# A change to a kernel

A Trainium2 kernel in raw Bass. Each change is traced through the code before it is run; then its result is given, and at the end why.

## The inputs

From the reference program:

~~~python
kernel_name = 'mk_lm_tower_d2_tok_ids768_r4_c98f64'
~~~

The reference program's inputs, by name, type and shape:

~~~text
x: int32 [8, 256]
mask_BS_i1_0: int32 [8, 256]
L0_tok_emb_word: float32 [8000, 192]
L0_tok_emb_pos: float32 [1024, 192]
L0_tok_emb_ln_s: float32 [192]
L0_tok_emb_ln_b: float32 [192]
L0_tok_Wq: float32 [4, 192, 192]
L0_tok_bq: float32 [4, 192]
L0_tok_Wk: float32 [4, 192, 192]
L0_tok_bk: float32 [4, 192]
L0_tok_Wv: float32 [4, 192, 192]
L0_tok_bv: float32 [4, 192]
L0_tok_Wo: float32 [4, 192, 192]
L0_tok_bo: float32 [4, 192]
L0_tok_ln1_s: float32 [4, 192]
L0_tok_ln1_b: float32 [4, 192]
L0_tok_W1: float32 [4, 192, 768]
L0_tok_b1: float32 [4, 768]
L0_tok_W2: float32 [4, 768, 192]
L0_tok_b2: float32 [4, 192]
L0_tok_ln2_s: float32 [4, 192]
L0_tok_ln2_b: float32 [4, 192]
L0_attn_W_qkv: float32 [192, 576]
L0_attn_W_proj: float32 [192, 192]
L0_attn_b_proj: float32 [192]
L0_attn_temp: float32 [8, 1, 1]
L0_ffn_Wg: float32 [192, 4]
L0_ffn_bg: float32 [4]
L0_ffn_W1: float32 [4, 192, 768]
L0_ffn_b1: float32 [4, 768]
L0_ffn_W2: float32 [4, 768, 192]
L0_ffn_b2: float32 [4, 192]
L1_attn_Wqkv: float32 [192, 576]
L1_attn_Wproj: float32 [192, 192]
L1_attn_bproj: float32 [192]
L1_ffn_W1: float32 [8, 768, 192]
L1_ffn_b1: float32 [8, 768]
L1_ffn_W2: float32 [8, 192, 768]
L1_ffn_b2: float32 [8, 192]
L1_ffn_Wr1: float32 [192, 192]
L1_ffn_br1: float32 [192]
L1_ffn_Wr2: float32 [8, 192]
L1_ffn_br2: float32 [8]
~~~

## The kernel

This version passes the check below. Parts that the changes do not touch are left out, as marked.

~~~python
from contextlib import ExitStack
import numpy as np
import concourse.bass as bass
from concourse import mybir
ALU = mybir.AluOpType
ACT = mybir.ActivationFunctionType
F32, F32R = mybir.dt.float32, mybir.dt.float32r
F16, BF16, I32 = mybir.dt.float16, mybir.dt.bfloat16, mybir.dt.int32
U32 = mybir.dt.uint32
AX = mybir.AxisListType
P = 128
B, S, D, FF = 8, 256, 192, 768
NT = B * S // P
NG, GT = 4, 4
GW = GT * P
D2 = D - P
LAYERS, HEADS, DH, WIN = 4, 12, 16, 64
FC = FF // P
VOCAB = 8000
SEG = 960
# ... lines 21 to 24 left out
PROBS = 6
XC_H, XC_D = 8, 24
SLOT = 256
EXPERTS, PICKS = (4, 8), (1, 2)
TILES = tuple((NT * P * k + e * (SLOT - 1)) // SLOT for e, k in zip(EXPERTS, PICKS))
SUBS = tuple(2 * n for n in TILES)
class Sig:
    AHEAD = 32
    def __init__(self, ctx, nc, name, per=0, base=None):
        self.sem, self.per = ctx.enter_context(nc.semaphore(name)), per
        self.base = self.AHEAD if base is None else base
    def start(self, eng):
        eng.sem_inc(self.sem, self.base)
    def at(self, turn, n):
        return self.base + turn * self.per + n
class Chain:
    def __init__(self, ctx, nc, eng, name, alone=None):
        self.alone = alone
        self.eng, self.sem, self.n, self.turn, self.stride, self.base = (
            eng, ctx.enter_context(nc.semaphore(name)), 0, 0, 0, 0)
    def mark(self, ins):
        ins.then_inc(self.sem, 1)
        self.n += 1
        return self.n
    def done(self, n):
        self.eng.wait_ge(self.sem, self.base + self.turn * self.stride + n)
        if self.alone:
            self.alone(self.eng)
    def link(self, ins):
        self.done(self.mark(ins))
    def enter(self, turn, stride):
        self.base, self.n, self.turn, self.stride = self.base + self.n, 0, turn, stride
    def round_up(self):
        assert 0 < self.n < self.stride, self.n
        self.done(self.n)
        self.eng.sem_inc(self.sem, self.stride - self.n)
    def leave(self, turns):
        self.base, self.n, self.turn, self.stride = self.base + turns * self.stride, 0, 0, 0
def build_tower(nc, a, out, stop=None):
    ctx = ExitStack()
    with ctx:
        def sb(name, shape, dt=F32):
            return ctx.enter_context(nc.sbuf_tensor(name, shape, dt))
        def sig(name, per=0, base=None):
            return Sig(ctx, nc, name, per, base)
        ident = sb("ident", [P, P])
        ident16 = ident[:, :].bitcast(BF16)
# ... lines 72 to 77 left out
        xn = sb("xn", [P, NT, 256])
        hb = sb("hb", [P, NT, D])
# ... lines 80 to 84 left out
        vf = sb("vf", [P, 4, D])
        vr = sb("vr", [P, 2, D])
        v3 = sb("v3", [P, 2, GT, HEADS, 3, DH], BF16)
        prob = sb("prob", [P, 2, PROBS, 2 * P])
        pth = sb("pth", [P, 3, 4 * P], F16)
        ptl = sb("ptl", [P, 2, 4 * P], F16)
        mask = sb("mask", [P, NT, D], BF16)
# ... lines 92 to 100 left out
        wa = [sb(f"wa_{n}", [P, SEG], F32R) for n in ("hi", "lo", "second", "second_lo")]
        wb = [sb(f"wb_{n}", [P, SEG], F32R) for n in ("hi", "lo", "second", "second_lo")]
        w2 = [sb(f"w2_{j}", [P, FC, D]) for j in range(2)]
        fbuf = sb("fbuf", [P, 4, GW])
        bqk = sb("bqk", [P, 6])
        b1 = [sb(f"b1_{j}", [P, FC]) for j in range(2)]
        row_bv, row_bo = sb("row_bv", [P, D]), sb("row_bo", [P, D])
        row_b2 = [sb(f"row_b2_{j}", [P, D]) for j in range(2)]
# ... lines 109 to 126 left out
        prefer = sb("prefer", [P, 8])
        flat = lambda tile, dims: tile.rearrange(dims)
# ... lines 129 to 134 stand in the diff
        def part(n, dt=F32, dims=None, **sizes):
            nonlocal table
# ... lines 137 to 142 stand in the diff
        d_slot = part(23)
# ... lines 144 to 155 stand in the diff
        d_who_i = part(23, I32)
        d_free = part(46)
        put_at, get_at = part(46, U32), part(46, U32)
        gt = [qf[:, 0, j * 8 * NT:(j + 1) * 8 * NT].rearrange("p (t n) -> p t n", n=8) for j in range(3)]
        gm = [qf[:, 0, (24 + j) * NT:(25 + j) * NT] for j in range(3)]
# ... lines 161 to 164 left out
        bank = [ctx.enter_context(nc.psum_tensor(f"bank{i}", [P, 512], F32)) for i in range(8)]
        BX, BS, BM, BT, BV, BU, BY = [0, 1], [0, 1, 2], [3, 4, 5], [4, 5], [6, 7], [2, 3], [4, 5, 6, 7]
        BO = [2, 3, 4, 5]
        L = LAYERS
# ... lines 169 to 174 left out
        mask_in, mask_ok = sig("mask_in", base=0), sig("mask_ok", base=0)
# ... lines 176 to 183 left out
        xt_done = sig("xt_done", per=3 * NT)
        xh_ready = sig("xh_ready", per=3 * NT)
        xx_ready = sig("xx_ready", per=3 * NT)
# ... lines 187 to 208 left out
        xn_ready = sig("xn_ready")
# ... lines 210 to 212 left out
        xc_s_ready, xc_e_ready, xc_p_ready = sig("xc_s_ready"), sig("xc_e_ready"), sig("xc_p_ready")
        xc_k_ready, xc_kt_done = sig("xc_k_ready"), sig("xc_kt_done")
# ... lines 215 to 220 stand in the diff
        aux_in = sig("aux_in", base=0)
        seg_q_in, seg_q_ready = sig("att1_segment_in", base=0), sig("att1_segment_ready")
# ... lines 223 to 231 left out
        lane_ready = sig("lane_ready", per=2, base=0)
        slots_done = sig("slots_done", per=1, base=0)
# ... lines 234 to 241 stand in the diff
        e_hi_ready = sig("e_hi_ready", base=0)
        e_lo_ready = sig("e_lo_ready", base=0)
        e_u_done = sig("e_u_done", base=0)
# ... lines 245 to 254 stand in the diff
        def pe_transpose(pe, it, k, t, src, ready, turn, n):
            pe.wait_ge(ready.sem, ready.at(turn, n))
            pe.wait_ge(xx_ready.sem, xx_ready.at(it, k * NT + t - 1))
            for c in range(2):
                last = nc.tensor.transpose(bank[BX[t % 2]][:, c * P:c * P + P],
                                           src[:, t, c * P:c * P + P], ident[:, :])
            last.then_inc(xt_done.sem, 1)
        def pe_features(o, w, c0, g):
            tk, c = slice(g * GW, g * GW + GW), slice(c0, c0 + P)
            hi, lo, second, second_lo = w
# ... lines 265 to 269 left out
        def pe_tokens(o, w, c0, n, t):
            tk, c = slice(t * P, t * P + P), slice(c0, c0 + n)
            hi, lo, second, second_lo = w
            nc.tensor.matmul(o, xx[:, 0, tk], hi[:, c], start=True, stop=False)
            nc.tensor.matmul(o, xx[:, 0, tk], lo[:, c], start=False, stop=False)
            nc.tensor.matmul(o, xx[:, 2, tk], hi[:, c], start=False, stop=False)
            nc.tensor.matmul(o, xx[:, 1, tk], second[:, c], start=False, stop=False)
            return nc.tensor.matmul(o, xx[:, 1, tk], second_lo[:, c], start=False, stop=True)
# ... lines 278 to 306 left out
        def next_projection(p):
            g, k = p // PAIRS_G + 1, p % PAIRS_G
            if g < NG and k % 2 == 1 and k < 20:
                return g, k // 2
            return None
        def pe_scores(pe, it, u, banded):
# ... lines 313 to 320 left out
                             start=True, stop=False)
            nc.tensor.matmul(o, q, kl[r:r + 32, g % 2, hd // 4, s0 + ks.start:s0 + ks.stop],
# ... lines 323 to 330 stand in the diff
                for c in range(2):
                    last = nc.tensor.transpose(bank[BT[p % 2]][:, (2 * e + c) * P:(2 * e + c) * P + P],
                                               prob[:, qt, hd % PROBS, c * P:c * P + P], ident[:, :])
# ... lines 334 to 351 left out
        def pe_attention(pe, it, banded, w, before):
# ... lines 353 to 356 left out
            pe.wait_ge(xx_ready.sem, xx_ready.at(*before["xx"](NT)))
# ... lines 358 to 370 left out
        def pe_out(pe, it, w, c0, g, xt):
            for t in range(GT * g, GT * g + GT):
                pe.wait_ge(xx_ready.sem, xx_ready.at(*xt(t)))
                pe.wait_ge(o_read.sem, o_read.at(it, t - 3))
                pe_tokens(bank[BO[t % 4]][:, 0:D], w, c0, D, t).then_inc(o_done.sem, 1)
        def pe_hidden(pe, it, k, w, w2, sigs, before):
            u_done, f_ready, y_done, y_read = sigs
            for n in range(NG * FC + 2):
                if n in before:
                    before[n]()
                if n < NG * FC:
                    g, c = n // FC, n % FC
                    if c == 0 and k is not None:
                        pe.wait_ge(xx_ready.sem, xx_ready.at(it, k * NT + GT * (g + 1)))
# ... lines 385 to 395 left out
        def act_split(act, it, k, t):
            act.wait_ge(xt_done.sem, xt_done.at(it, k * NT + t + 1))
            nc.scalar.activation(xx[:, 0:2, t * P:t * P + P],
                                 bank[BX[t % 2]][:, 0:2 * P].rearrange("p (a n) -> p a n", a=2),
                                 ACT.Copy).then_inc(xh_ready.sem, 1)
        def act_qk(act, it, g, i, banded):
# ... lines 402 to 406 left out
            if banded:
                nc.scalar.activation(qf[:, n % 2, :], o, ACT.Identity, bias=bqk[:, i:i + 1])
                nc.scalar.activation(hi, o, ACT.Identity, bias=bqk[:, i:i + 1]).then_inc(qf_ready.sem, 1)
            else:
                sc = DH ** -0.5 if i < 3 else 1.0
                nc.scalar.activation(qf[:, n % 2, :], o, ACT.Copy, scale=sc)
                nc.scalar.activation(hi, o, ACT.Copy, scale=sc).then_inc(qf_ready.sem, 1)
        def act_exp(act, it, u, banded):
# ... lines 415 to 424 left out
            nc.scalar.activation(prob[:, qt, hd % PROBS, c0:c0 + n], scores_at(u, n), ACT.Exp,
                                 bias=neg_max[:, tile_no % 2, hd:hd + 1], scale=-1.0 if banded else 1.0,
                                 accum_out=row_sum[:, tile_no % 2, hd:hd + 1]).then_inc(exp_done.sem, 1)
            if hd == HEADS - 1 and banded:
                nc.scalar.activation(pad_exp[:, tile_no % 2, :], neg_max[:, tile_no % 2, :], ACT.Exp,
                                     bias=lo_rows_q4[:, :]).then_inc(pad_ready.sem, 1)
        def act_hi(act, it, p):
            act.wait_ge(t_done.sem, t_done.at(it, p + 1))
            act.wait_ge(pv_done.sem, pv_done.at(it, p - 2))
            nc.scalar.activation(pth[:, p % 3, :], bank[BT[p % 2]][:, :], ACT.Copy).then_inc(hi_ready.sem, 1)
# ... lines 435 to 554 left out
        def dve_residual(dve, ch, it, half, g, hb_n=None):
# ... lines 556 to 585 left out
        def dve_norm_in(dve, ch, it, half, turn):
            for g in range(NG + 1):
                if g < NG:
                    dve_stats(dve, ch, it, half, g, None)
                if g:
                    dve_normalise(dve, ch, it, half * NG + g, g - 1)
            if turn is not None:
                for t in range(NT):
                    dve_split(dve, it, turn, t)
# ... lines 595 to 621 left out
        def pool_weights(ch, w, c1, c0=0):
# ... lines 623 to 650 left out
        def pe_xc_front(pe, b):
            for i in range(2):
                t = 2 * b + i
                pe.wait_ge(xc_qk_ready.sem, xc_qk_ready.at(0, 2 * (b - 1) + i + 1))
                pe_tokens(bank[3 + i][:, 0:2 * D], wa, 0, 2 * D, t).then_inc(xc_qk_done.sem, 1)
# ... lines 656 to 708 left out
        def act_xc_front(act, b):
            for i in range(2):
# ... lines 711 to 713 left out
                nc.scalar.activation(qkt(b, i), bank[3 + i][:, 0:2 * D], ACT.Copy).then_inc(xc_qk_ready.sem, 1)
# ... lines 715 to 718 left out
        def act_xc_exp(act, b):
            act.wait_ge(xc_s_ready.sem, xc_s_ready.at(0, b + 1))
            act.wait_ge(xc_p_ready.sem, xc_p_ready.at(0, b))
            for s in range(2):
                last = nc.scalar.activation(xc_s[0:96, 1, s, :], xc_s[0:96, 0, s, :], ACT.Exp,
                                            bias=xc_small[0:96, 1, s:s + 1],
# ... lines 725 to 769 left out
        def dve_first(ch, dst, src, n):
            bc = lambda m: m[:, :].unsqueeze(2).to_broadcast([P, NT, n])
            ch.link(nc.vector.tensor_reduce(gm[0][:, :], src, AX.X, ALU.max))
            ch.link(nc.vector.tensor_tensor(gt[1][:, :, 0:n], src, bc(gm[0]), ALU.is_equal))
            ch.link(nc.vector.tensor_tensor(gt[1][:, :, 0:n], gt[1][:, :, 0:n],
# ... lines 775 to 781 stand in the diff
        lanes = prob_16[:, 0:2 * NT * P].rearrange("p (b n) -> p b n", n=P)
        columns = lambda m: prob_16[:, 2 * NT * P:2 * NT * P + NT * PICKS[m] * SUBS[m]]\
# ... lines 784 to 789 stand in the diff
            for g in range(NG):
                tg = slice(GT * g, GT * g + GT)
                sp.wait_ge(xn_ready.sem, xn_ready.at(0, (2 * m + 1) * NT + GT * (g + 1)))
                sp.dma_start(x[:, tg, :], xn[:, tg, :]).then_inc(rows_out.sem, 16)
        def sp_tiles(sp, m):
            seg, w2n, b1n, b2n = names[m]
            sp.wait_ge(who_ready.sem, who_ready.at(m, 1))
            for i, G in enumerate(span(m)):
# ... lines 798 to 800 left out
                    sp.wait_ge(rows_out.sem, rows_out.at(m, 16 * 4))
                if G >= 2:
# ... lines 803 to 825 stand in the diff
            alone(pool)
            nc.gpsimd.tensor_tensor(seqs(m), columns(m), d_seq[:, 0:n].unsqueeze(2).to_broadcast([P, n, SUBS[m]]),
                                    ALU.mult).then_inc(seq_ready.sem, 1)
        def pool_tiles(pool, m, between):
            first, end = span(m)[0], span(m)[-1] + 1
            def get(G, s):
# ... lines 832 to 834 left out
                pool.indirect_dma_start(out=rows_in[:, 2 * (G % 2) + s, :], out_offset=None, in_=x_rows,
                                        in_offset=bass.IndirectOffsetOnAxis(ap=get_at[:, i:i + 1], axis=0))\
# ... lines 837 to 848 stand in the diff
                get(G, 0)
                get(G, 1)
            for G in range(first, end + 1):
# ... lines 852 to 857 stand in the diff
                    between(pool)
        def pe_places(pe, m):
# ... lines 860 to 878 left out
        def pe_tiles(pe, m):
# ... lines 880 to 889 left out
            def up(n):
                G, c = n // FC, n % FC
                hi, lo, second, second_lo = (wa, wb)[G % 2]
                tk, o, w = slice(SLOT * (G % 2), SLOT * (G % 2) + SLOT), bank[BU[n % 2]][:, 0:SLOT], slice(c * P, c * P + P)
# ... lines 894 to 896 left out
                if n >= 2:
                    pe.wait_ge(e_f_ready.sem, n - 1)
                nc.tensor.matmul(o, hi[:, w], xx[:, 0, tk], start=True, stop=False)
                nc.tensor.matmul(o, hi[:, w], xx[:, 2, tk], start=False, stop=False)
                nc.tensor.matmul(o, lo[:, w], xx[:, 0, tk], start=False, stop=False)
                nc.tensor.matmul(o, second[:, w], xx[:, 1, tk], start=False, stop=False)
                nc.tensor.matmul(o, second_lo[:, w], xx[:, 1, tk], start=False, stop=True).then_inc(e_u_done.sem, 1)
            def down(n):
# ... lines 905 to 916 stand in the diff
                if n < FC * end:
                    up(n)
                if n - 2 >= FC * first:
# ... lines 920 to 922 left out
        def act_tiles(act, m, func):
            first, end = span(m)[0], span(m)[-1] + 1
            def high(G, i):
                if i == 0:
                    act.wait_ge(e_raw_in[G % 2].sem, 16 * (G // 2 + 1))
                    if G >= 2:
                        act.wait_ge(e_u_done.sem, FC * (G - 1))
                nc.scalar.activation((wa, wb)[G % 2][2 * i][:, 0:FF], raw_e[G % 2][:, i, :], ACT.Copy)\
                    .then_inc(e_hi_ready.sem, 1)
            def split(G):
                for s in range(2):
                    tk = slice(SLOT * (G % 2) + s * P, SLOT * (G % 2) + s * P + P)
                    act.wait_ge(e_turned.sem, 2 * G + s + 1)
                    nc.scalar.activation(xx[:, 0:2, tk], bank[BX[s]][:, 0:2 * P].rearrange("p (a n) -> p a n", a=2),
                                         ACT.Copy).then_inc(e_high_ready.sem, 1)
            high(first, 0)
            high(first, 1)
            split(first)
# ... lines 941 to 952 stand in the diff
                    if c == 4:
                        split(G + 1)
        def dve_tiles(dve, m):
            first, end = span(m)[0], span(m)[-1] + 1
            def low(G, i):
                dve.wait_ge(e_hi_ready.sem, 2 * G + i + 1)
                rows = slice(0, P if i == 0 else D2)
                hi, lo, second, second_lo = (wa, wb)[G % 2]
# ... lines 961 to 963 left out
            def split(G):
                for s in range(2):
                    tk, ps = slice(SLOT * (G % 2) + s * P, SLOT * (G % 2) + s * P + P), bank[BX[s]]
                    dve.wait_ge(e_high_ready.sem, 2 * G + s + 1)
                    nc.vector.tensor_tensor(xx[:, 2, tk], ps[:, 0:P], xx[:, 0, tk].bitcast(F32), ALU.subtract)
                    nc.vector.scalar_tensor_tensor(xx[:, 1, tk], in0=xx[:, 1, tk].bitcast(F32), scalar=lo_rows[:, :],
                                                   in1=ps[:, P:2 * P], op0=ALU.mult, op1=ALU.add)\
# ... lines 971 to 982 stand in the diff
            for G in range(first, end):
# ... lines 984 to 991 left out
        def dve_places(dve, ch, m, firsts):
# ... lines 993 to 1001 left out
            dve.sem_inc(chosen_ready.sem, 1)
# ... lines 1003 to 1019 left out
            ch.link(v.tensor_tensor(place, before[:, 0:NT, :],
                                    d_first[:, 0:e].unsqueeze(1).to_broadcast([P, NT, e]), ALU.add))
            for i in range(k):
                ch.link(v.tensor_tensor(mine, firsts[i], place, ALU.mult))
                ch.link(v.tensor_reduce(d_pos[:, i * NT:i * NT + NT], mine, AX.X, ALU.add))
# ... lines 1025 to 1030 stand in the diff
                .then_inc(column_ready.sem, 1)
            for i in range(2):
                at = slice(i * b // 2, (i + 1) * b // 2)
                v.tensor_tensor(lanes[:, at, :], lane.unsqueeze(1).to_broadcast([P, b // 2, P]),
# ... lines 1035 to 1044 left out
            dve.sem_inc(slots_ready.sem, 1)
        @block.sync
        def _(sp):
# ... lines 1048 to 1050 left out
            for k, src in enumerate(("L0_tok_emb_ln_s", "L0_tok_emb_ln_b")):
                dst = (ln_s, ln_b)[k]
                sp.dma_start(dst[:, 1, :], a[src].unsqueeze(0).to_broadcast([P, D])).then_inc(const_in.sem, 16)
            sp.dma_start(hb[:, 0:2, :], a["L0_tok_emb_pos"]).then_inc(const_in.sem, 16)
# ... lines 1055 to 1057 left out
            sp.dma_start(hb[:, 4:6, :], a["window"]).then_inc(mask_in.sem, 16)
            def load_x(it):
                sp.dma_start(raw[:, :, :], a["seg_a"][it, :, :, :]).then_inc(rows_x.sem, 16)
                sp.dma_start(row_bv[:, :], a["bv"][it, :, :].to_broadcast([P, D])).then_inc(rows_x.sem, 16)
                sp.dma_start(bqk[:, :], a["bqk"][it, :, :]).then_inc(rows_x.sem, 16)
            load_x(0)
            sp.dma_start(row_bo[:, :], a["bo"][0, :, :].to_broadcast([P, D])).then_inc(rows_bo.sem, 16)
            with sp.Fori(0, L) as it:
                sp.wait_ge(wa_ready.sem, wa_ready.at(it, 1))
                sp.wait_ge(h_ready.sem, h_ready.at(it, 0))
                sp.dma_start(raw[:, :, :], a["seg_b"][it, :, :, :]).then_inc(rows_y.sem, 16)
                sp.dma_start(w2[0][:, :, :], a["w2"][it, :, :, :]).then_inc(rows_y.sem, 16)
                sp.dma_start(b1[0][:, :], a["b1"][it, :, :]).then_inc(rows_y.sem, 16)
                for dst, src in ((row_b2[0][:, :], "b2"), (ln_s[:, 0, :], "ln1_s"), (ln_b[:, 0, :], "ln1_b"),
                                 (ln_s[:, 1, :], "ln2_s"), (ln_b[:, 1, :], "ln2_b")):
                    sp.dma_start(dst, a[src][it, :, :].to_broadcast([P, D])).then_inc(rows_y.sem, 16)
                sp.wait_ge(hb_ready.sem, hb_ready.at(it, 0))
                sp.dma_start(row_bo[:, :], a["bo"][it + 1, :, :].to_broadcast([P, D])).then_inc(rows_bo.sem, 16)
# ... lines 1076 to 1082 left out
            for dst, src in ((xc_temp[:, :], "xc_temp"), (xc_mask[:, :, :], "xc_mask"), (xc_wp[:, :, :], "xc_wp"),
                             (prefer[:, :], "prefer"), (br1[:, :], "br1"), (wr2[:, :, :], "wr2"),
                             (row_bg[:, :], "bg"), (row_br2[:, :], "br2")):
                if src in ("bg", "br2"):
                    src = a[src].unsqueeze(0).to_broadcast([P, dst.shape[1]])
                else:
                    src = a[src]
                sp.dma_start(dst, src).then_inc(aux_in.sem, 16)
            sp.dma_start(d_lists, a["lists"]).then_inc(lists_in.sem, 16)
            sp.dma_start(raw[:, 0, 0:3 * P], a["lists_16"]).then_inc(lists_in.sem, 16)
            sp_rows(sp, 0)
            sp_tiles(sp, 0)
            sp.wait_ge(lists_ok.sem, 1)
# ... lines 1096 to 1101 left out
            sp.dma_start(row_bo[:, :], a["bproj"].unsqueeze(0).to_broadcast([P, D])).then_inc(rows_bo.sem, 16)
# ... lines 1103 to 1107 left out
            if stop is None:
                o = out.rearrange("(t p) d -> p t d", p=P)
                for g in range(NG):
                    tg = slice(GT * g, GT * g + GT)
                    sp.wait_ge(sum_ready.sem, sum_ready.at(0, g + 2))
                    sp.dma_start(o[:, tg, :], h[:, tg, 0:D]).then_inc(out_done.sem, 16)
# ... lines 1114 to 1119 left out
        def _(pool):
# ... lines 1121 to 1125 left out
            nc.gpsimd.memset(prob[:, 1, :, 0:WIN], 0.0).then_inc(zeroed.sem, 1)
            pool.wait_ge(zeroed.sem, 1)
            pool.wait_ge(tok_ok.sem, 1)
            for t in range(NT):
                pool.indirect_dma_start(out=h[:, t, 0:D], out_offset=None, in_=a["L0_tok_emb_word"],
                                        in_offset=bass.IndirectOffsetOnAxis(ap=toku[:, t:t + 1], axis=0))\
                    .then_inc(gathered.sem, 16)
            pool.wait_ge(rows_x.sem, 48)
            pool_weights(ch, wa, SEG).then_inc(wa_ready.sem, 1)
            pool.wait_ge(rows_bo.sem, 16)
            for g in range(NG + 1):
                if g < NG:
                    pool_rstd(pool, ch, 0, g + 1 - NG, g, 1e-12)
                if g:
                    if g == 1:
                        pool.wait_ge(mask_ok.sem, 1)
                    pool_hb(pool, 0, -NT, g - 1, row_bo)
            with pool.Fori(0, L) as it:
# ... lines 1144 to 1153 left out
                pool_weights(ch, wa, SEG).then_inc(wa_ready.sem, 1)
# ... lines 1155 to 1184 left out
            def next_weights(pool):
                pool.wait_ge(seg_q_in.sem, seg_q_in.at(0, 16))
                pool.wait_ge(e_u_done.sem, FC * (TILES[0] - 1))
# ... lines 1188 to 1190 left out
            pool.wait_ge(e_u_done.sem, FC * TILES[0])
            pool_weights(ch, wa, D).then_inc(seg_q_ready.sem, 1)
            pool.wait_ge(rows_bo.sem, rows_bo.at(L + 1, 16))
            pool.wait_ge(sum_ready.sem, sum_ready.at(0, 1))
            for t in range(NT):
                nc.gpsimd.tensor_tensor(hb[:, t, :], h[:, t, 0:D], row_bo[:, :], ALU.add).then_inc(hb_ready.sem, 1)
# ... lines 1197 to 1208 left out
        def _(act):
# ... lines 1210 to 1219 left out
            for t in range(NT):
                act_split(act, L, 0, t)
            for b in range(B + 1):
                if b < B:
                    act_xc_front(act, b)
# ... lines 1225 to 1232 stand in the diff
            act_attention(act, L, False, beside(lambda t: act_split(act, L, 2, t)))
            for t in range(NT):
                act_split(act, L + 1, 0, t)
            for t in range(NT):
                act_split(act, L + 1, 1, t)
            for g in range(NG):
                for s in range(2):
# ... lines 1240 to 1242 left out
                    nc.scalar.activation(fbuf[0:m, 2 * (g % 2) + s, :], bank[BU[s]][0:m, :], ACT.Relu,
                                         bias=br1[0:m, s:s + 1]).then_inc(r_ready.sem, 1)
            act.wait_ge(g2_max.sem, g2_max.at(0, 1))
            nc.scalar.activation(gm[2][:, :], gm[2][:, :], ACT.Exp).then_inc(g2_exp.sem, 1)
            act_tiles(act, 1, ACT.Relu)
        @block.vector
        def _(dve):
# ... lines 1250 to 1254 left out
            nc.vector.memset(wb[3][D2:P, :].bitcast(F32), 0.0).then_inc(padded.sem, 1)
# ... lines 1256 to 1277 left out
            dve.sem_inc(mask_ok.sem, 1)
# ... lines 1279 to 1310 left out
            for b in range(B + 1):
# ... lines 1312 to 1314 left out
                    dve_xc_logits(dve, ch, b)
# ... lines 1316 to 1331 stand in the diff
            dve_norm_in(dve, ch, L + 1, 0, None)
            for t in range(GT):
# ... lines 1334 to 1351 left out
            nc.vector.tensor_tensor(gm[2][:, :], gm[0][:, :], gm[2][:, :], ALU.subtract).then_inc(g2_max.sem, 1)
            dve_places(dve, ch, 1, (gate[:, :, :], gt[2][:, :, :]))
            dve_tiles(dve, 1)
            dve.wait_ge(g2_exp.sem, g2_exp.at(0, 1))
# ... lines 1356 to 1368 stand in the diff
        @block.tensor
        def _(pe):
            for s in (xt_done, proj_done, s_done, t_done, pv_done, o_done, u_done, y_done, xc_qk_done, xc_v_done,
# ... lines 1372 to 1376 left out
            with pe.Fori(0, L) as it:
# ... lines 1378 to 1380 left out
                pe.wait_ge(xx_ready.sem, xx_ready.at(it, GT))
# ... lines 1382 to 1399 left out
            pe.wait_ge(xx_ready.sem, xx_ready.at(L, NT))
            pe.wait_ge(aux_in.sem, 16 * 8)
            pe.wait_ge(zeroed.sem, 2)
            for b in range(B + 1):
                if b < B:
                    pe_xc_front(pe, b)
                    pe_xc_gram(pe, b)
                if b:
# ... lines 1408 to 1418 stand in the diff
            for t in range(GT):
                pe_transpose(pe, L, 2, t, xn, xn_ready, 0, 2 * NT + t + 1)
            pe.wait_ge(seg_q_ready.sem, seg_q_ready.at(0, 1))
            pe.wait_ge(xx_ready.sem, xx_ready.at(L, 2 * NT + GT))
# ... lines 1423 to 1434 left out
            pe.wait_ge(xx_ready.sem, xx_ready.at(L + 1, 2 * NT))
            for g in range(NG + 1):
# ... lines 1437 to 1440 left out
                if g:
                    pe.wait_ge(r_ready.sem, r_ready.at(0, 2 * g))
                    for t in range(GT * (g - 1), GT * g):
                        tk = slice(t % GT * P, t % GT * P + P)
# ... lines 1445 to 1457 left out
    return np.concatenate([w, w], axis=-2).reshape(w.shape[:-3] + (HEADS * 2 * DH,))
def lay_out(i):
# ... lines 1460 to 1475 left out
    o["window"] = np.stack(win, 1).astype(np.float32)
    o["x"] = np.ascontiguousarray(n["x"].reshape(NT, P).T)
    o["mask_BS_i1_0"] = n["mask_BS_i1_0"]
    o["L0_tok_emb_word"] = g("emb_word")
# ... lines 1480 to 1486 stand in the diff
    o["w2"] = g("W2").reshape(LAYERS, FC, P, D).transpose(0, 2, 1, 3)
    bqk = np.concatenate([pack_heads(g("bq")), pack_heads(g("bk"))], -1).reshape(LAYERS, 6, P)
    o["bqk"] = np.concatenate([bqk, np.zeros_like(bqk[:1])]).transpose(0, 2, 1)
# ... lines 1490 to 1502 left out
    two = lambda w: np.stack([w[:P], np.concatenate([w[P:], np.zeros((P - D2,) + w.shape[1:], w.dtype)])], 1)
# ... lines 1504 to 1513 left out
    one = lambda v: np.broadcast_to(np.asarray(v, np.float32).reshape(1, -1), (P, np.size(v)))
# ... lines 1515 to 1521 stand in the diff
    o["e1_b2"] = n["L1_ffn_b2"][:, None]
    wq, wk, wv = np.split(n["L1_attn_Wqkv"], 3, axis=1)
# ... lines 1524 to 1539 left out
~~~

## The check

Each version is built for the chip and then run in the instruction-level simulator with its race detector on. The run must end, and the outputs must be finite and agree with the reference within bounds. A version can fail by a data race, a semaphore race, a deadlock, NaN or inf, wrong values, a read of memory that it has not written, or a refusal by the build. The simulator fills memory that was never written with NaN and refuses most reads of bytes that still belong to an earlier tile.

## Change 1, to the kernel above

~~~diff
--- before.py
+++ after.py
@@ -129,6 +129,10 @@
         spare = flat(xn[:, :, :], "p t d -> p (t d)")
         raw_e = [spare[:, 2 * FF * j:2 * FF * (j + 1)].rearrange("p (a n) -> p a n", a=2) for j in range(2)]
         rows_in = spare[:, 4 * FF:4 * FF + 4 * 256].rearrange("p (s n) -> p s n", s=4)
+        third = flat(hb[:, :, :], "p t d -> p (t d)")
+        w2_e = [w2[0][:, :, :], w2[1][:, :, :], third[:, 0:FC * D].rearrange("p (c d) -> p c d", c=FC)]
+        row_b2_e = [row_b2[0][:, :], row_b2[1][:, :], third[:, FC * D:FC * D + D]]
+        b1_e = [b1[0][:, :], b1[1][:, :], third[:, FC * D + D:FC * D + D + FC]]
         v3_16 = flat(v3[:, :, :, :, :, :], "p a b c d e -> p (a b c d e)")
         prob_16 = flat(prob[:, :, :, :], "p a s n -> p (a s n)").bitcast(BF16)
         table = flat(mask[:, :, :], "p t d -> p (t d)").bitcast(F32)
@@ -137,6 +141,7 @@
             got, table = table[:, 0:n], table[:, n:]
             got = got.bitcast(dt) if dt != F32 else got
             return got.rearrange(dims, **sizes) if dims else got
+        d_lists = table[:, 0:192]
         d_col = part(46)
         d_tile = part(8)
         d_base = part(72, dims="p (a e) -> p a e", a=9)
@@ -144,12 +149,13 @@
         d_own = part(1)
         d_none = part(2)
         d_seq = part(32)
+        wg = part(8, dims="p (a e) -> p a e", a=2)
         d_16 = part(192, BF16, "p (a n) -> p a n", a=3)
         below, every, lane = d_16[:, 0, :], d_16[:, 1, :], d_16[:, 2, :]
         chosen = part(68, BF16)
         d_sum = part(128)
         d_mul = part(128)
-        d_pos, d_div, d_pos_i, d_mod = part(32), part(32), part(32, I32), part(32, I32)
+        d_pos, d_div, d_pos_i, d_mod, d_odd = part(32), part(32), part(32, I32), part(32, I32), part(32, I32)
         d_many, d_more = part(8), part(64, dims="p (e j) -> p e j", e=8)
         d_wide, d_first = part(72), part(9)
         d_past, d_who = part(184), part(23)
@@ -215,6 +221,8 @@
         xc_pt_done, xc_pt_ready = sig("xc_pt_done"), sig("xc_pt_ready")
         xc_y_done, xc_y_ready = sig("xc_y_done"), sig("xc_y_ready")
         xc_o_done, xc_o_ready = sig("xc_o_done"), sig("xc_o_ready")
+        gx_done, gx_ready = sig("gx_done", base=0), sig("gx_ready", base=0)
+        logits_done, logits_ready = sig("logits_done", base=0), sig("logits_ready", base=0)
         gates_done = sig("gates_done")
         r_done, r_ready = sig("router_hidden_done"), sig("router_hidden_ready")
         g2_done, g2_max, g2_exp = sig("router_done"), sig("router_max"), sig("router_exp")
@@ -234,8 +242,11 @@
         slots_ready = sig("slots_ready", per=1, base=0)
         e_rows_in = [sig(f"e_rows_in_{j}", base=0) for j in range(2)]
         e_raw_in = [sig(f"e_raw_in_{j}", base=0) for j in range(2)]
-        e_w2_in = [sig(f"e_w2_in_{j}", base=0) for j in range(2)]
-        e_sent = sig("e_sent", base=0)
+        e_b1_in = [sig(f"e_b1_in_{j}", base=0) for j in range(3)]
+        e_w2_in = [sig(f"e_w2_in_{j}", base=0) for j in range(3)]
+        e_b2_in = [sig(f"e_b2_in_{j}", base=0) for j in range(3)]
+        e_sent = [sig(f"e_sent_{s}", base=0) for s in range(2)]
+        merged = sig("merged", per=NG, base=0)
         e_turned = sig("e_turned", base=0)
         e_high_ready = sig("e_high_ready", base=0)
         e_x_ready = sig("e_x_ready", base=0)
@@ -245,10 +256,10 @@
         e_f_ready = sig("e_f_ready", base=0)
         e_y_done = sig("e_y_done", base=0)
         e_y_ready = sig("e_y_ready", base=0)
-        sums_in = [sig(f"sums_in_{g}", per=16, base=0) for g in range(NG)]
+        sums_in = [sig(f"sums_in_{g}", base=0) for g in range(NG)]
         put_back = sig("put_back", base=0)
         x_rows = nc.dram_tensor("x_rows", (NT * P, 256), F32, kind="Internal").ap()
-        y_rows = nc.dram_tensor("y_rows", ((2 * NT + 1) * P, D), F32, kind="Internal").ap()
+        y_rows = [nc.dram_tensor(f"y_rows_{s}", ((2 * NT + 1) * P, D), F32, kind="Internal").ap() for s in range(2)]
         block = ctx.enter_context(nc.Block())
         def alone(eng):
             eng.sem_inc(passed[eng.engine].sem, 1)
@@ -323,8 +334,9 @@
                              start=False, stop=True).then_inc(s_done.sem, 1)
         def pe_turn_probs(pe, it, p):
             pe.wait_ge(lo_ready.sem, lo_ready.at(it, p - 1))
-            nc.tensor.matmul(bank[BT[p % 2]][:, :].rearrange("p (a n) -> p a n", a=2), ident16[:, 0:P],
-                             ident16.unsqueeze(1).to_broadcast([P, 2, 2 * P]), start=True, stop=True)
+            if not next_projection(p + 2):
+                nc.tensor.matmul(bank[BT[p % 2]][:, :].rearrange("p (a n) -> p a n", a=2), ident16[:, 0:P],
+                                 ident16.unsqueeze(1).to_broadcast([P, 2, 2 * P]), start=True, stop=True)
             pe.wait_ge(exp_done.sem, exp_done.at(it, 2 * p + 2))
             for e in range(2):
                 _, qt, hd = where(2 * p + e)
@@ -775,7 +787,6 @@
                                             prefer[:, 0:n].unsqueeze(1).to_broadcast([P, NT, n]), ALU.mult))
             ch.link(nc.vector.tensor_reduce(gm[1][:, :], gt[1][:, :, 0:n], AX.X, ALU.max))
             ch.link(nc.vector.tensor_tensor(dst, gt[1][:, :, 0:n], bc(gm[1]), ALU.is_equal))
-        d_lists = mask[:, :, :].rearrange("p t d -> p (t d)").bitcast(F32)[:, 0:184]
         names = (("e0_seg", "e0_w2", "e0_b1", "e0_b2"), ("e1_seg", "e1_w2", "e1_b1", "e1_b2"))
         span = lambda m: range(sum(TILES[:m]), sum(TILES[:m + 1]))
         halves = lambda m: range(NT * PICKS[m])
@@ -784,6 +795,10 @@
             .rearrange("p (b q) -> p b q", q=SUBS[m])
         owns = lambda m: v3_16[:, 0:NT * PICKS[m] * SUBS[m]].rearrange("p (b q) -> p b q", q=SUBS[m])
         seqs = lambda m: v3_16[:, 1536:1536 + NT * PICKS[m] * SUBS[m]].rearrange("p (b q) -> p b q", q=SUBS[m])
+        sums = lambda k: (hb[:, :, :], flat(prob[:, :, :, :], "p a s n -> p (a s n)")
+                          .rearrange("p (t d) -> p t d", d=D))[k]
+        odd_sums = lambda g, k: spare[:, (2 * (g % 2) + k) * GT * D:(2 * (g % 2) + k + 1) * GT * D]\
+            .rearrange("p (t d) -> p t d", d=D)
         marks = lambda m: chosen[:, 0:(NT + 1) * EXPERTS[m]].rearrange("p (t e) -> p t e", e=EXPERTS[m])
         def sp_rows(sp, m):
             x = x_rows.rearrange("(t p) d -> p t d", p=P)
@@ -803,23 +818,36 @@
                     sp.wait_ge(e_lo_ready.sem, 2 * (G - 1))
                 sp.dma_start(raw_e[j], a[seg][bass.ds(e, 1), :, :, :].rearrange("e p a n -> (e p) a n"))\
                     .then_inc(e_raw_in[j].sem, 16)
-                if G >= 2:
-                    sp.wait_ge(e_y_done.sem, FC * (G - 1))
-                    sp.wait_ge(e_y_ready.sem, 2 * (G - 1))
-                sp.dma_start(w2[j][:, :, :], a[w2n][bass.ds(e, 1), :, :, :].rearrange("e p c n -> (e p) c n"))\
+                j = G % 3
+                if G >= 3:
+                    sp.wait_ge(e_f_ready.sem, FC * (G - 2))
+                    sp.wait_ge(e_y_done.sem, FC * (G - 2))
+                    sp.wait_ge(e_y_ready.sem, 2 * (G - 2))
+                sp.dma_start(b1_e[j], a[b1n][bass.ds(e, 1), :, :].rearrange("e p c -> (e p) c"))\
+                    .then_inc(e_b1_in[j].sem, 16)
+                sp.dma_start(w2_e[j], a[w2n][bass.ds(e, 1), :, :, :].rearrange("e p c n -> (e p) c n"))\
                     .then_inc(e_w2_in[j].sem, 16)
-                sp.dma_start(b1[j][:, :], a[b1n][bass.ds(e, 1), :, :].rearrange("e p c -> (e p) c"))\
-                    .then_inc(e_w2_in[j].sem, 16)
-                sp.dma_start(row_b2[j][:, :], a[b2n][bass.ds(e, 1), :, :].rearrange("e a d -> (e a) d")
-                             .to_broadcast([P, D])).then_inc(e_w2_in[j].sem, 16)
+                sp.dma_start(row_b2_e[j], a[b2n][bass.ds(e, 1), :, :].rearrange("e a d -> (e a) d")
+                             .to_broadcast([P, D])).then_inc(e_b2_in[j].sem, 16)
         def sp_sums(sp, m):
-            sp.wait_ge(e_sent.sem, 32 * (span(m)[-1] + 1))
-            y = y_rows[0:NT * P * PICKS[m], :].rearrange("(t p) d -> p t d", p=P)
-            second = flat(prob[:, :, :, :], "p a s n -> p (a s n)").rearrange("p (t d) -> p t d", d=D)
+            y = [r[0:NT * P * PICKS[m], :].rearrange("(t p) d -> p t d", p=P) for r in y_rows]
+            for s in range(2):
+                sp.wait_ge(e_sent[s].sem, 16 * (span(m)[-1] + 1))
             for g in range(NG):
+                if g >= 2:
+                    sp.wait_ge(merged.sem, merged.at(m, g - 1))
                 for k in range(PICKS[m]):
                     tg, tk = slice(GT * g, GT * g + GT), slice(k * NT + GT * g, k * NT + GT * g + GT)
-                    sp.dma_start((hb, second)[k][:, tg, :], y[:, tk, :]).then_inc(sums_in[g].sem, 16)
+                    sp.dma_start(sums(k)[:, tg, :], y[0][:, tk, :]).then_inc(sums_in[g].sem, 16)
+                    sp.dma_start(odd_sums(g, k), y[1][:, tk, :]).then_inc(sums_in[g].sem, 16)
+        def dve_merge(dve, ch, m, g):
+            dve.wait_ge(sums_in[g].sem, 32 * (PICKS[m] if m == 0 else PICKS[0] + PICKS[1]))
+            for k in range(PICKS[m]):
+                tg, tk = slice(GT * g, GT * g + GT), slice(k * NT + GT * g, k * NT + GT * g + GT)
+                ch.mark(nc.vector.copy_predicated(sums(k)[:, tg, :], d_odd[:, tk].unsqueeze(2).to_broadcast([P, GT, D]),
+                                                  odd_sums(g, k)))
+            ch.done(ch.n)
+            dve.sem_inc(merged.sem, 1)
         def pool_seq(pool, m):
             n = NT * PICKS[m]
             pool.wait_ge(column_ready.sem, column_ready.at(m, 1))
@@ -837,12 +865,12 @@
                     .then_inc(e_rows_in[G % 2].sem, 16)
             def put(G, s):
                 pool.wait_ge(e_y_ready.sem, 2 * G + s + 1)
-                if 2 * G + s > 0:
-                    pool.wait_ge(e_sent.sem, 16 * (2 * G + s))
+                if G > 0:
+                    pool.wait_ge(e_sent[s].sem, 16 * G)
                 i = 2 * (G - first) + s
-                pool.indirect_dma_start(out=y_rows, in_=vf[:, 2 * (G % 2) + s, :], in_offset=None,
+                pool.indirect_dma_start(out=y_rows[s], in_=vf[:, 2 * (G % 2) + s, :], in_offset=None,
                                         out_offset=bass.IndirectOffsetOnAxis(ap=put_at[:, i:i + 1], axis=0))\
-                    .then_inc(e_sent.sem, 16)
+                    .then_inc(e_sent[s].sem, 16)
             pool.wait_ge(rows_out.sem, rows_out.at(m, 16 * 4))
             pool.wait_ge(slots_ready.sem, slots_ready.at(m, 1))
             for G in (first, first + 1):
@@ -852,6 +880,7 @@
                 for s in range(2):
                     if G > first:
                         put(G - 1, s)
+                for s in range(2):
                     if G + 2 < end:
                         get(G + 2, s)
                 if G == end - 2 and between:
@@ -905,12 +934,12 @@
                 G, c = n // FC, n % FC
                 pe.wait_ge(e_f_ready.sem, n + 1)
                 if c == 0:
-                    pe.wait_ge(e_w2_in[G % 2].sem, 48 * (G // 2 + 1))
+                    pe.wait_ge(e_w2_in[G % 3].sem, 16 * (G // 3 + 1))
                     if G >= 2:
                         pe.wait_ge(e_y_ready.sem, 2 * (G - 1))
                 for s in range(2):
                     last = nc.tensor.matmul(bank[BY[2 * (G % 2) + s]][:, 0:D], fbuf[:, n % 4, s * P:s * P + P],
-                                            w2[G % 2][:, c, :], start=(c == 0), stop=(c == FC - 1))
+                                            w2_e[G % 3][:, c, :], start=(c == 0), stop=(c == FC - 1))
                 last.then_inc(e_y_done.sem, 1)
             turn(first)
             for n in range(FC * first, FC * end + 2):
@@ -941,12 +970,12 @@
             for n in range(FC * first, FC * end):
                 G, c = n // FC, n % FC
                 if c == 0:
-                    act.wait_ge(e_w2_in[G % 2].sem, 48 * (G // 2 + 1))
+                    act.wait_ge(e_b1_in[G % 3].sem, 16 * (G // 3 + 1))
                 act.wait_ge(e_u_done.sem, n + 1)
                 if n >= 4:
                     act.wait_ge(e_y_done.sem, n - 3)
                 nc.scalar.activation(fbuf[:, n % 4, 0:SLOT], bank[BU[n % 2]][:, 0:SLOT], func,
-                                     bias=b1[G % 2][:, c:c + 1]).then_inc(e_f_ready.sem, 1)
+                                     bias=b1_e[G % 3][:, c:c + 1]).then_inc(e_f_ready.sem, 1)
                 if G + 1 < end:
                     if c in (0, 2):
                         high(G + 1, c // 2)
@@ -971,12 +1000,12 @@
                         .then_inc(e_x_ready.sem, 1)
             def finish(G):
                 dve.wait_ge(e_y_done.sem, FC * (G + 1))
-                dve.wait_ge(e_w2_in[G % 2].sem, 48 * (G // 2 + 1))
+                dve.wait_ge(e_b2_in[G % 3].sem, 16 * (G // 3 + 1))
                 for s in range(2):
                     if G >= 2:
-                        dve.wait_ge(e_sent.sem, 16 * (2 * (G - 2) + s + 1))
+                        dve.wait_ge(e_sent[s].sem, 16 * (G - 1))
                     nc.vector.tensor_tensor(vf[:, 2 * (G % 2) + s, :], bank[BY[2 * (G % 2) + s]][:, 0:D],
-                                            row_b2[G % 2][:, :], ALU.add).then_inc(e_y_ready.sem, 1)
+                                            row_b2_e[G % 3], ALU.add).then_inc(e_y_ready.sem, 1)
             low(first, 0)
             low(first, 1)
             split(first)
@@ -1025,6 +1054,7 @@
             b = NT * k
             ch.link(v.tensor_copy(d_pos_i[:, 0:b], d_pos[:, 0:b]))
             ch.link(v.tensor_scalar(d_mod[:, 0:b], d_pos_i[:, 0:b], P - 1, None, ALU.bitwise_and))
+            ch.mark(v.tensor_scalar(d_odd[:, 0:b], d_pos_i[:, 0:b], P, None, ALU.bitwise_and))
             ch.link(v.tensor_tensor(d_div[:, 0:b], d_pos[:, 0:b], d_mod[:, 0:b], ALU.subtract))
             v.tensor_tensor(columns(m), d_col[:, 0:q].unsqueeze(1).to_broadcast([P, b, q]),
                             d_div[:, 0:b].unsqueeze(2).to_broadcast([P, b, q]), ALU.is_equal)\
@@ -1225,8 +1255,20 @@
                 if b:
                     act_xc_exp(act, b - 1)
                     act_xc_back(act, b - 1)
-            for t in range(NT):
-                act_split(act, L, 1, t)
+            act.sem_inc(xh_ready.sem, NT)
+            def logits(g):
+                act.wait_ge(logits_done.sem, g + 1)
+                nc.scalar.activation(third[0:4, GW * g:GW * g + GW], bank[2 + g % 2][0:4, :], ACT.Copy)\
+                    .then_inc(logits_ready.sem, 1)
+            for g in range(NG):
+                for t in range(GT * g, GT * g + GT):
+                    act.wait_ge(gx_done.sem, t + 1)
+                    nc.scalar.activation(fbuf[:, 2 * (g % 2):2 * (g % 2) + 2, t % GT * P:t % GT * P + P],
+                                         bank[BX[t % 2]][:, 0:2 * P].rearrange("p (a n) -> p a n", a=2), ACT.Copy)\
+                        .then_inc(gx_ready.sem, 1)
+                if g:
+                    logits(g - 1)
+            logits(NG - 1)
             act_tiles(act, 0, ACT.Gelu)
             for t in range(GT):
                 act_split(act, L, 2, t)
@@ -1316,16 +1358,17 @@
                 if b:
                     dve_xc_out(dve, b - 1)
             dve.wait_ge(xc_o_ready.sem, xc_o_ready.at(0, NT))
-            dve_norm_in(dve, ch, L, 1, 1)
+            dve_norm_in(dve, ch, L, 1, None)
+            dve.sem_inc(xx_ready.sem, NT)
             dve.wait_ge(gates_done.sem, gates_done.at(0, 1))
-            ch.link(nc.vector.tensor_tensor(gt[0][:, :, 0:4], bank[2][:, 0:4 * NT].rearrange("p (t n) -> p t n", n=4),
+            ch.link(nc.vector.tensor_tensor(gt[0][:, :, 0:4], bank[4][:, 0:4 * NT].rearrange("p (t n) -> p t n", n=4),
                                             row_bg[:, :].unsqueeze(1).to_broadcast([P, NT, 4]), ALU.add))
             dve_first(ch, gate[:, :, 0:4], gt[0][:, :, 0:4], 4)
             dve_places(dve, ch, 0, (gate[:, :, 0:4],))
             dve_tiles(dve, 0)
             for g in range(NG):
                 tg = slice(GT * g, GT * g + GT)
-                dve.wait_ge(sums_in[g].sem, sums_in[g].at(0, 16))
+                dve_merge(dve, ch, 0, g)
                 ch.mark(nc.vector.tensor_tensor(h[:, tg, 0:D], h[:, tg, 0:D], hb[:, tg, :], ALU.add))
             ch.done(ch.n)
             dve.sem_inc(sum_ready.sem, 1)
@@ -1356,13 +1399,12 @@
             ch.link(nc.vector.tensor_scalar(gm[0][:, :], gm[2][:, :], 1.0, None, ALU.add))
             ch.link(nc.vector.reciprocal(gm[1][:, :], gm[0][:, :]))
             ch.link(nc.vector.tensor_tensor(gm[2][:, :], gm[2][:, :], gm[1][:, :], ALU.mult))
-            second = flat(prob[:, :, :, :], "p a s n -> p (a s n)").rearrange("p (t d) -> p t d", d=D)
             for g in range(NG):
-                dve.wait_ge(sums_in[g].sem, sums_in[g].at(1, 32))
+                dve_merge(dve, ch, 1, g)
                 for k in range(2):
                     for t in range(GT * g, GT * g + GT):
                         ch.mark(nc.vector.scalar_tensor_tensor(
-                            h[:, t, 0:D], in0=(hb, second)[k][:, t, :], scalar=gm[1 + k][:, t:t + 1], in1=h[:, t, 0:D],
+                            h[:, t, 0:D], in0=sums(k)[:, t, :], scalar=gm[1 + k][:, t:t + 1], in1=h[:, t, 0:D],
                             op0=ALU.mult, op1=ALU.add))
                     ch.done(ch.n)
                 dve.sem_inc(sum_ready.sem, 1)
@@ -1408,11 +1450,28 @@
                     pe_xc_back(pe, b - 1)
                 if b < B:
                     pe_xc_turn(pe, b)
-            for t in range(NT):
-                pe_transpose(pe, L, 1, t, xn, xn_ready, 0, NT + t + 1)
-            pe.wait_ge(xx_ready.sem, xx_ready.at(L, 2 * NT))
-            for t in range(NT):
-                last = pe_tokens(bank[2][:, 4 * t:4 * t + 4], wa, 3 * D, 4, t)
+            pe.sem_inc(xt_done.sem, NT)
+            for g in range(NG + 2):
+                if g < NG:
+                    for t in range(GT * g, GT * g + GT):
+                        pe.wait_ge(xn_ready.sem, xn_ready.at(0, NT + t + 1))
+                        if t >= 2:
+                            pe.wait_ge(gx_ready.sem, t - 1)
+                        for c in range(2):
+                            last = nc.tensor.transpose(bank[BX[t % 2]][:, c * P:c * P + P],
+                                                       xn[:, t, c * P:c * P + P], ident[:, :])
+                        last.then_inc(gx_done.sem, 1)
+                if g >= 2:
+                    pe.wait_ge(logits_ready.sem, g - 1)
+                    for t in range(GT * (g - 2), GT * (g - 1)):
+                        last = nc.tensor.transpose(bank[4][:, 4 * t:4 * t + 4],
+                                                   third[0:4, t * P:t * P + P], ident[0:4, 0:4])
+                if 1 <= g <= NG:
+                    pe.wait_ge(gx_ready.sem, GT * g)
+                    f, o = 2 * ((g - 1) % 2), bank[2 + (g - 1) % 2][0:4, :]
+                    nc.tensor.matmul(o, wg[:, 0, :], fbuf[:, f, :], start=True, stop=False)
+                    nc.tensor.matmul(o, wg[0:D2, 1, :], fbuf[0:D2, f + 1, :], start=False, stop=True)\
+                        .then_inc(logits_done.sem, 1)
             last.then_inc(gates_done.sem, 1)
             pe_places(pe, 0)
             pe_tiles(pe, 0)
@@ -1480,7 +1539,6 @@
     o["L0_tok_emb_pos"] = np.ascontiguousarray(g("emb_pos")[:S].reshape(2, P, D).transpose(1, 0, 2))
     o["L0_tok_emb_ln_s"], o["L0_tok_emb_ln_b"] = g("emb_ln_s"), g("emb_ln_b")
     xc = n["L0_attn_W_qkv"].reshape(D, D, 3).transpose(0, 2, 1).reshape(D, 3 * D)
-    xc = np.concatenate([xc, n["L0_ffn_Wg"]], axis=-1)
     seg_a = pack_segment(pack_heads(g("Wq")), pack_heads(g("Wk")), g("Wv"))
     o["seg_a"] = np.concatenate([seg_a, pack_segment(xc)[None]])
     o["seg_b"] = pack_segment(g("Wo"), g("W1"))
@@ -1515,7 +1573,8 @@
     r, e = row[:, None], np.arange(8)
     base = SLOT * (e[None, :] < np.arange(9)[:, None])
     o["lists"] = np.concatenate([one(P * np.arange(46)), one(SLOT * e), one(base), one(SLOT * np.arange(23)),
-                                 r + 1, NT * P + 1 + r, 2 * NT * P + 1 + r, one(P * np.arange(2 * NT))], 1).astype(np.float32)
+                                 r + 1, NT * P + 1 + r, 2 * NT * P + 1 + r, one(P * np.arange(2 * NT)),
+                                 two(n["L0_ffn_Wg"]).reshape(P, 8)], 1).astype(np.float32)
     o["lists_16"] = np.concatenate([r < row[None, :], np.ones((P, P)), one(row)], 1).astype(np.float32)
     o["e1_w2"] = n["L1_ffn_W2"].transpose(0, 2, 1).reshape(8, FC, P, D).transpose(0, 2, 1, 3)
     o["e1_b1"] = n["L1_ffn_b1"].reshape(8, FC, P).transpose(0, 2, 1)
~~~

### Trace

1. Hunks in order.
- `third` over `hb` (16*192 = 3072 floats): third expert slots `w2_e[2]`, `row_b2_e[2]`, `b1_e[2]`.
- `d_lists` widened to 192; `wg` and `d_odd` added in the `mask` bytes.
- New signals `gx_*`, `logits_*`, `e_b1_in`, `e_w2_in`, `e_b2_in` (three each), `e_sent[s]`, `merged`; `sums_in` loses `per`; `y_rows` becomes two tensors.
- `pe_turn_probs`: the dummy matmul becomes conditional.
- `sums`, `odd_sums`; `sp_tiles` uses `G % 3`; `sp_sums` loads both halves; `dve_merge` added.
- `put` uses one semaphore per half, and both puts precede the gets.
- Down matmuls, activation bias and `finish` take the new slots.
- Gate logits: new path on PE, ACT and DVE through banks 0 to 4, `fbuf` and `third`.
- Host: Wg moves from the segment to `lists`.

2. Table sums. The parts 46+8+72+23+1+2+32 give 184, and `wg` makes 192, as `d_lists` takes. The host gives 46+8+72+23+3+32+8 = 192 in that order; `two(Wg)` is [128,2,4], flattened to (a e). The remaining parts are 192+68+128+128+160+72+81+207+23+46+92 = 1197, total 1389 of 1536 floats. The layout fits.

3. `third`. Weights occupy 0:1152, the row 1152:1344 and b1 1344:1350, inside 3072. Could the G=2 load land while PE still transposes logits out of `third`? `sp_tiles` begins with `sp.wait_ge(who_ready.sem, ...)`. The printed flow puts routing after DVE's `gates_done` wait, and `gates_done` is raised by the last logits transpose. That orders the load. TILES is 11 and 23, so m=1 starts at G=11, and 11 % 3 = 2 uses `hb` again; routing for m=1 follows the second attention, and the who_ready wait again orders the load after earlier hb work. `sp_sums` overwrites `hb` only after `e_sent[s]` reaches 16*end, and each send follows `finish`, which follows `e_y_done`.

4. Expert slot reuse. G=3: SP waits `e_f_ready` 6, `e_y_done` 6, `e_y_ready` 2, thus all of G=0. G=5 waits 18, 18, 6: all of G=2. G=33 waits 186, 186, 62: all of G=30. Each slot semaphore gets 16 per use, and readers wait `16 * (G // 3 + 1)`: 16 at G=2, 192 at G=33. Only one DMA per semaphore is in flight, which respects the Trainium skill's "DMA: Bandwidth & Descriptors" warning that two in-flight DMAs sharing a semaphore can satisfy an early wait.

5. Sends. `put(G,s)` waits `16*G` on `e_sent[s]`; `finish(G)` waits `16*(G-1)`, the count after tile G-2 is sent. vf slot 2*(G%2)+s is therefore free. Does grouping both puts before the gets deadlock? Pool at G needs finish(G-1), whose two halves do not depend on rows of G+2; rows of G+1 were requested one trip earlier. No cycle follows from printed lines.

6. Gate pipeline. PE g=0: transposes t=0..3, with t=2 waiting `gx_ready` 1. g=1: t=4..7, then `gx_ready` 4, matmul into bank 2. ACT copies 0..7, then `logits(0)` waits `logits_done` 1. PE g=2: t=10 needs 9 copies; ACT reaches it after logits(0), already supplied. g=3: t=14 needs 13; ACT needs `logits_done` 2, raised at PE's g=2. g=5: `logits_ready` 4, transposes 12..15, `gates_done`. It terminates.
Reuse of fbuf slots 0:2 at ACT g=2 follows the `logits_done` 1 wait. Bank 2 is rewritten at PE g=3 after `logits_ready` 2. DVE reads bank 4 only after `gates_done`. Shapes: wg [128,4] by fbuf [128,512] gives [4,512]; [64,4] by [64,512] is the second half; the transpose of [4,128] gives [128,4] at 4t. One bank each, legal fp32 operands.

7. Who writes `wg` before PE reads it? `sp.dma_start(d_lists, a["lists"]).then_inc(lists_in.sem, 16)`. PE's printed waits at this stage include `aux_in` 128, `zeroed`, `gx_ready`, and `xn_ready` from DVE. None names `lists_in`, and issue after aux_in DMAs gives no completion order. The earlier waits on `lists_in` and the producer of `lists_ok` are left out; if DVE or ACT waits before the norm, `xn_ready` or `gx_ready` carries the order. This stays an open risk, not a shown fault.

8. Replacement counts. PE adds 16 to `xt_done`, ACT 16 to `xh_ready`, DVE 16 to `xx_ready`. The k=2 transpose at t=0 needs xx_ready n=31, met at 32; splits need n=33 onward. Earlier k=0 increments were already observed: PE waited `xx_ready.at(L, NT)`, reached through both other engines. No mixture results.

9. Parity. `d_div = d_pos - d_mod` picks column 128*i, and i = 2*(G-first)+s, so bit 128 of d_pos is s. `d_odd = d_pos_i & P` is 0 or 128 in int32, used as a mask. Its `ch.mark` is covered by the following `ch.link`. m=0 fills 16 columns, m=1 fills 32.

10. Merge. `odd_sums(g,k)` ends at 4*768 = 3072 of 4096 floats; it overlaps `raw_e` only, whose readers finished before the last sends. g=2 waits `merged` 1, g=3 waits 2; for m=1 these are 5 and 6. `sums_in[g]` reaches 32 after m=0 and 32+64 = 96 after m=1; the waits are 32 and 96. `copy_predicated` has matching [P,4,192] SBUF operands starting at partition 0, and `ch.done` precedes both the `merged` increment and the add.

11. Unwritten rows. A token with s=1 writes only `y_rows[1]`; the same row of `y_rows[0]` is never written, yet `sp_sums` loads it. Those bytes are NaN in `hb`. Does a NaN reach arithmetic? For odd tokens the predicated copy replaces the whole 192-wide row; for even tokens the odd buffer is not selected. A select, unlike a multiply by zero, discards NaN, so the sum sees finite values. The transport itself is a DMA of never-written DRAM; a strict reading would refuse it, and no printed line initialises it.

12. Dummy matmul. Skipping it leaves only the transposes writing BT, which overwrite their columns and read no prior content. It had no wait or increment of its own.

13. Host segment. xc drops from 580 to 576 columns; the new path no longer reads columns 576:580 of `wa`. `pack_segment` is left out, and nothing printed depends on the narrower width.

14. Weighing. All traced counts, slots and shapes agree. Two exposures remain: unwritten `y_rows` rows moved by DMA, which would surface as a NaN or unwritten-read failure, and `wg` read without a printed `lists_in` wait, which could be a race. The riskiest new access is the load of half-written `y_rows`; `copy_predicated(sums(k)..., d_odd..., odd_sums(g, k))` closes its numerical effect before the add. The forecast is a pass, with moderate confidence.

Verdict before the run: it passes the check (chance of passing: 62 in 100).

### Result

The version produced NaN or inf.

~~~text
NonfiniteError: y_rows_0 has 36480 nan elements, 37.109375%
~~~

## Trying a fix

Step 11 found this fault: each token's row is written in only one of the two `y_rows` tensors. One load of `sp_sums` moves 512 rows of 192, 98304 elements; 36480 NaN elements are 190 rows, 37.109375%. A repair must fill both tensors with finite values before the first `put`.

~~~diff
--- before.py
+++ after.py
@@ -833,5 +833,5 @@
             y = [r[0:NT * P * PICKS[m], :].rearrange("(t p) d -> p t d", p=P) for r in y_rows]
             for s in range(2):
-                sp.wait_ge(e_sent[s].sem, 16 * (span(m)[-1] + 1))
+                sp.wait_ge(e_sent[s].sem, 16 * (span(m)[-1] + 2))
             for g in range(NG):
                 if g >= 2:
@@ -866,6 +866,5 @@
             def put(G, s):
                 pool.wait_ge(e_y_ready.sem, 2 * G + s + 1)
-                if G > 0:
-                    pool.wait_ge(e_sent[s].sem, 16 * G)
+                pool.wait_ge(e_sent[s].sem, 16 * (G + 1))
                 i = 2 * (G - first) + s
                 pool.indirect_dma_start(out=y_rows[s], in_=vf[:, 2 * (G % 2) + s, :], in_offset=None,
@@ -1004,5 +1003,5 @@
                 for s in range(2):
                     if G >= 2:
-                        dve.wait_ge(e_sent[s].sem, 16 * (G - 1))
+                        dve.wait_ge(e_sent[s].sem, 16 * G)
                     nc.vector.tensor_tensor(vf[:, 2 * (G % 2) + s, :], bank[BY[2 * (G % 2) + s]][:, 0:D],
                                             row_b2_e[G % 3], ALU.add).then_inc(e_y_ready.sem, 1)
@@ -1121,4 +1120,8 @@
             sp.dma_start(d_lists, a["lists"]).then_inc(lists_in.sem, 16)
             sp.dma_start(raw[:, 0, 0:3 * P], a["lists_16"]).then_inc(lists_in.sem, 16)
+            for s in range(2):
+                sp.dma_start(y_rows[s][0:2 * NT * P, :].rearrange("(t p) d -> p t d", p=P),
+                             a["L0_tok_emb_word"][0:2 * NT * P, :].rearrange("(t p) d -> p t d", p=P))\
+                    .then_inc(e_sent[s].sem, 16)
             sp_rows(sp, 0)
             sp_tiles(sp, 0)
~~~

All 4096 rows that either mixture loads become finite in both tensors, and the predicated copy drops the filler. The fill adds 16 to each `e_sent[s]`; every `put`, also the first, waits for it, and the `finish` and `sp_sums` counts rise by 16. No semaphore or SBUF space is added. Remaining risks are the embedding table's dtype and shape, likely float32 [8000, 192], the `copy_predicated` mask, and the `wg` ordering of step 7. Chance of passing: 77 in 100.

The patched version stopped with an error in the simulator.

~~~text
RuntimeError: Attempt to update semaphore #201 e_sent_0 in software dma but it must start at 0 and instead its value is 16
~~~

### A second try, on top of the first

The run does not judge the filler: the first patch fell short in its counter. `e_sent_0` is raised by the `put` transfers, indirect DMAs issued from `pool`, that is software DMA. The simulator demands that such a semaphore stand at 0 at its first software update. The fill, issued from `sp`, had already added 16, and the first `put` waited for exactly that 16, so the refusal was certain; `e_sent_1` had the same slip. The Trainium skill's "DMA: Bandwidth & Descriptors" states the same rule of a zero start. The fill needs a counter of its own, `y_filled`. `pool` waits for 32, both transfers complete, before any `put`, so the total cannot be met early. Each later `e_sent` increment carries that order to `sp_sums`, and the three `e_sent` counts return to those of change 1.

~~~diff
--- before.py
+++ after.py
@@ -248,4 +248,5 @@
         e_sent = [sig(f"e_sent_{s}", base=0) for s in range(2)]
         merged = sig("merged", per=NG, base=0)
+        y_filled = sig("y_filled", base=0)
         e_turned = sig("e_turned", base=0)
         e_high_ready = sig("e_high_ready", base=0)
@@ -833,5 +834,5 @@
             y = [r[0:NT * P * PICKS[m], :].rearrange("(t p) d -> p t d", p=P) for r in y_rows]
             for s in range(2):
-                sp.wait_ge(e_sent[s].sem, 16 * (span(m)[-1] + 2))
+                sp.wait_ge(e_sent[s].sem, 16 * (span(m)[-1] + 1))
             for g in range(NG):
                 if g >= 2:
@@ -866,5 +867,6 @@
             def put(G, s):
                 pool.wait_ge(e_y_ready.sem, 2 * G + s + 1)
-                pool.wait_ge(e_sent[s].sem, 16 * (G + 1))
+                if G > 0:
+                    pool.wait_ge(e_sent[s].sem, 16 * G)
                 i = 2 * (G - first) + s
                 pool.indirect_dma_start(out=y_rows[s], in_=vf[:, 2 * (G % 2) + s, :], in_offset=None,
@@ -873,4 +875,5 @@
             pool.wait_ge(rows_out.sem, rows_out.at(m, 16 * 4))
             pool.wait_ge(slots_ready.sem, slots_ready.at(m, 1))
+            pool.wait_ge(y_filled.sem, 32)
             for G in (first, first + 1):
                 get(G, 0)
@@ -1003,5 +1006,5 @@
                 for s in range(2):
                     if G >= 2:
-                        dve.wait_ge(e_sent[s].sem, 16 * G)
+                        dve.wait_ge(e_sent[s].sem, 16 * (G - 1))
                     nc.vector.tensor_tensor(vf[:, 2 * (G % 2) + s, :], bank[BY[2 * (G % 2) + s]][:, 0:D],
                                             row_b2_e[G % 3], ALU.add).then_inc(e_y_ready.sem, 1)
@@ -1123,5 +1126,5 @@
                 sp.dma_start(y_rows[s][0:2 * NT * P, :].rearrange("(t p) d -> p t d", p=P),
                              a["L0_tok_emb_word"][0:2 * NT * P, :].rearrange("(t p) d -> p t d", p=P))\
-                    .then_inc(e_sent[s].sem, 16)
+                    .then_inc(y_filled.sem, 16)
             sp_rows(sp, 0)
             sp_tiles(sp, 0)
~~~

Both `e_sent` semaphores now start at 0 and only software DMAs raise them, while `y_filled` is raised only from `sp`. The kernel stopped at the first `put`, after the fill was issued, so the embedding slice at least built. One more semaphore is spent: `e_sent_0` is #201 and the rest of the printed declarations are few, so 256 should suffice. Unproven still are the merge through `copy_predicated` with its `d_odd` mask and everything downstream of it. Chance of passing: 84 in 100.

The patched version passed the check.

The run confirms the separate `y_filled` counter and the slice that the fill reads, at least 4096 table rows of 192 in a dtype that the copy accepts. The patched version was not run on a chip. The skill's rule is not quite the one in the message: it asks for 0 at the first DMA use, which the fill from `sp` met, while the simulator asks for 0 at the first software DMA update. The fill only quiets the check: `copy_predicated` discards its values, so results stay as before. It gives up nothing of the change but adds two transfers, a semaphore and a wait. "A repair must fill both tensors" is too strong: scattering both halves into one `y_rows` also writes each loaded row.

## Why change 1 failed

The deciding rule is the stated check's own: a read of memory never written fails, and the simulator fills such memory with NaN. The DMA's source is inspected before `copy_predicated` can drop the rows. Before the change one `y_rows` took both halves, so each loaded row had a writer. A chip would discard the same stale bytes (not run).

The trace in hindsight. Step 11 reached the exact fault and closed it wrongly. It assumed that the predicated select makes the unwritten rows harmless, and step 14 repeated that. The load `sp.dma_start(sums(k)[:, tg, :], y[0][:, tk, :])` is itself the forbidden read, before any `dve_merge`. Only routing that put every loaded token in an even half could avoid it in `y[0]`, and such a token would then leave `y[1]` unwritten.

Step 11's own remark that "a strict reading would refuse it" should have decided the forecast. Its account of the arithmetic after the load holds.

Step 7 left open whether PE reads `wg` without a `lists_in` wait. The patches do not touch those lines and no race was reported, but the lines that would order the read are left out. The other counts recheck, among them 11 and 23 tiles, table total 1389 and the waits 186, 186 and 62.

To carry over. When a change splits one scattered DRAM buffer into two and still loads both densely, check that every row that a load takes from each is written before that load. A later select that discards the unwritten rows does not satisfy a check that inspects the DMA's own source.
